# A change to a kernel

A Trainium2 kernel in raw Bass. Each change is traced through the code before it is run; then its result is given, and at the end why.

## The inputs

From the reference program:

~~~python
kernel_name = 'mk_macaron_d1_jaxref_r8_92c561'
_drawn_inputs = setup_inputs
def setup_inputs(seed: int=0):
    np.random.seed(seed)
    _w = jnp.asarray
    def _L0_attn_setup():
        import jax, jax.numpy as jnp
        import numpy as np
        B, L, D_INNER, N_STATE, DT_RANK = (2, 128, 256, 16, 64)
        key = jax.random.key(seed)
        k0, k1, k2, k3 = jax.random.split(key, 4)
        x = jax.random.normal(k0, (B, L, D_INNER), dtype=jnp.float32)
        W_x = jax.random.normal(k1, (DT_RANK + 2 * N_STATE, D_INNER), dtype=jnp.float32) * 0.02
        W_dt = jax.random.uniform(k2, (D_INNER, DT_RANK), minval=-0.1, maxval=0.1, dtype=jnp.float32)
        inv_dt_min = float(np.log(np.expm1(0.001)))
        inv_dt_max = float(np.log(np.expm1(0.1)))
        b_dt = jax.random.uniform(k3, (D_INNER,), minval=inv_dt_min, maxval=inv_dt_max, dtype=jnp.float32)
        A_log = jnp.log(jnp.broadcast_to(jnp.arange(1, N_STATE + 1, dtype=jnp.float32), (D_INNER, N_STATE)))
        D = jnp.ones((D_INNER,), dtype=jnp.float32)
        return {'x': x, 'W_x': W_x, 'W_dt': W_dt, 'b_dt': b_dt, 'A_log': A_log, 'D': D}
    _L0_attn_in = _L0_attn_setup()
    def _L0_ffn_setup():
        import jax, jax.numpy as jnp
        import numpy as np
        SEQ, BS, D, F, E = (128, 2, 256, 256, 8)
        key = jax.random.key(seed)
        ks = jax.random.split(key, 8)
        s = 0.02
        return {'hidden_states': jax.random.normal(ks[0], (SEQ, BS, D), jnp.float32), 'router_w': jax.random.normal(ks[1], (D, E), jnp.float32) * s, 'gate_w': jax.random.normal(ks[2], (E, D, F), jnp.float32) * s, 'up_w': jax.random.normal(ks[3], (E, D, F), jnp.float32) * s, 'down_w': jax.random.normal(ks[4], (E, F, D), jnp.float32) * s, 'shared_gate_w': jax.random.normal(ks[5], (D, F), jnp.float32) * s, 'shared_up_w': jax.random.normal(ks[6], (D, F), jnp.float32) * s, 'shared_down_w': jax.random.normal(ks[7], (F, D), jnp.float32) * s}
    _L0_ffn_in = _L0_ffn_setup()
    _d = {'L0_attn_x': _L0_attn_in['x'], 'L0_attn_W_x': _L0_attn_in['W_x'], 'L0_attn_W_dt': _L0_attn_in['W_dt'], 'L0_attn_b_dt': _L0_attn_in['b_dt'], 'L0_attn_A_log': _L0_attn_in['A_log'], 'L0_attn_D': _L0_attn_in['D'], 'L0_ffn_router_w': _L0_ffn_in['router_w'], 'L0_ffn_gate_w': _L0_ffn_in['gate_w'], 'L0_ffn_up_w': _L0_ffn_in['up_w'], 'L0_ffn_down_w': _L0_ffn_in['down_w'], 'L0_ffn_shared_gate_w': _L0_ffn_in['shared_gate_w'], 'L0_ffn_shared_up_w': _L0_ffn_in['shared_up_w'], 'L0_ffn_shared_down_w': _L0_ffn_in['shared_down_w']}
    _x0 = _d['L0_attn_x']
    _d['L0_attn_x'] = jax.random.normal(jax.random.fold_in(jax.random.key(seed), 1), (4, 512, 256), dtype=_x0.dtype)
    del _x0
    return _d
def setup_inputs(seed=0):
    import zlib
    import numpy as np
    out = dict(_drawn_inputs(seed))
    spreads = {'L0_attn_D': (1.0, 0.2)}
    factors = {'L0_attn_W_x': 4.722,
     'L0_attn_W_dt': 8.0,
     'L0_attn_b_dt': 7.197,
     'L0_attn_A_log': 6.79,
     'L0_ffn_router_w': 8.0,
     'L0_ffn_gate_w': 8.0,
     'L0_ffn_up_w': 8.0,
     'L0_ffn_down_w': 8.0,
     'L0_ffn_shared_gate_w': 4.54,
     'L0_ffn_shared_up_w': 4.483,
     'L0_ffn_shared_down_w': 4.482}
    for name, (base, spread) in spreads.items():
        noise = np.random.default_rng([zlib.crc32(name.encode()), seed]).standard_normal(out[name].shape)
        drawn = base * np.exp(spread * noise) if base else spread * noise
        out[name] = jnp.asarray(drawn.astype(out[name].dtype))
    for name, factor in factors.items():
        out[name] = (out[name] * factor).astype(out[name].dtype)
    return out
~~~

## The kernel

This version passes the check below. Parts that the changes do not touch are left out, as marked.

~~~python
from contextlib import ExitStack
import concourse.bass as bass
from concourse import mybir
ALU = mybir.AluOpType
ACT = mybir.ActivationFunctionType
AX = mybir.AxisListType
F32 = mybir.dt.float32
BF16 = mybir.dt.bfloat16
I32 = mybir.dt.int32
U32 = mybir.dt.uint32
P = 128
LN_EPS = 1e-5
def macaron_kernel(nc, x, w_xT, w_dtT, b_dt, a_log, d_skip, router_w, gate_w, up_w, down_w,
                   sh_gate_w, sh_up_w, sh_down_w, out):
    BATCH, L, D = x.shape
    E, _, F = gate_w.shape
    R = w_dtT.shape[0]
    N = a_log.shape[1]
    KC = D // P
    LT = L // P
    GT = BATCH * LT
    TOK = GT * P
# ... lines 23 to 25 left out
    SHARED = E
# ... lines 27 to 31 left out
    with ExitStack() as ctx:
        def sb(name, shape, dt=F32):
            return ctx.enter_context(nc.sbuf_tensor(name, shape, dt))
        def sem(name):
            return ctx.enter_context(nc.semaphore(name))
        x_sb = sb("x_sb", [P, GT, D])
        xn = sb("xn", [P, GT, D])
        xnT = sb("xnT", [P, KC, TOK])
        w_gu = sb("w_gu", [P, KC, E + 1, 2 * F])
        w_dn = sb("w_dn", [P, KC, E + 1, D])
        w_rt = sb("w_rt", [P, KC, E])
        w_x = sb("w_x", [P, KC, R + 3 * 2 * N])
        w_dt = sb("w_dt", [R, D])
        b_sb = sb("b_sb", [P, KC])
        d_sb = sb("d_sb", [P, KC])
# ... lines 47 to 49 left out
        dt_sb = sb("dt_sb", [P, KC, TOK])
        dtx = sb("dtx", [P, KC, TOK])
        bc_parts = sb("bc_parts", [96, TOK], BF16)
        ident = sb("ident", [P, P])
        before = sb("before", [P, P], BF16)
        ones = sb("ones", [P, P], BF16)
        pick = sb("pick", [96, 2 * N], BF16)
# ... lines 57 to 74 left out
        n_tiles = sb("n_tiles", [P, E])
        tiles_upto = sb("tiles_upto", [P, E])
        ones_e = sb("ones_e", [P, E])
        start_e = sb("start_e", [P, 2, E])
        slot_m = sb("slot_m", [P, 4, E, GT])
        slot_f = sb("slot_f", [P, GT])
        slot = sb("slot", [P, GT], U32)
        past = sb("past", [P, NR, E])
        expert_f = sb("expert_f", [P, NR])
        expert = sb("expert", [P, NR], I32)
        xg = sb("xg", [P, 4, D])
        tt = sb("tt", [P, 2, 4, P])
        th = sb("th", [P, 2, F])
        q_sb = sb("q_sb", [P, 2, F])
        h_sb = sb("h_sb", [P, 2, F])
        y_sb = sb("y_sb", [P, 4, D])
        da = sb("da", [P, 2, KC, L])
        dbx = sb("dbx", [P, 2, KC, L])
        hs = sb("hs", [P, 2, KC, L])
        gs = sb("gs", [P, 2, KC, L])
        c_sb = sb("c_sb", [P, 2, L])
# ... lines 96 to 114 stand in the diff
        router_in = sem("router_in")
        shared_in = sem("shared_in")
        experts_in = sem("experts_in")
        zeros_set = sem("zeros_set")
        zeros_out = sem("zeros_out")
        consts = sem("consts")
        pool_chain = sem("pool_chain")
        dve_chain = sem("dve_chain")
        ln_stats, ln_rstd, ln_xn, ln_tp, ln_xnT = (sem(f"ln_{s}") for s in ("stats", "rstd", "xn", "tp", "xnT"))
        rt_logits, rt_top, rt_exp, rt_onehot, rt_count, rt_read, rt_slot, rt_expert, rt_scaled, rt_scattered = (
            sem(f"rt_{s}") for s in ("logits", "top", "exp", "onehot", "count", "read", "slot", "expert", "scaled",
                                     "scattered"))
        sh_gu, sh_tanh, sh_mul, sh_hidden, sh_y, sh_x = (
            sem(f"sh_{s}") for s in ("gu", "tanh", "mul", "hidden", "y", "x"))
        ff_gu, ff_tanh, ff_mul, ff_hidden, ff_tp, ff_tpc, ff_y, ff_yc = (
            sem(f"ff_{s}") for s in ("gu", "tanh", "mul", "hidden", "tp", "tpc", "y", "yc"))
        ff_in = [sem(f"ff_in{u}") for u in range(4)]
        ff_out = [sem(f"ff_out{u}") for u in range(4)]
# ... lines 133 to 144 stand in the diff
        @block.sync
        def _(sp):
            def rows_of(b):
                return slice(b * LT, (b + 1) * LT)
            for b in range(BATCH):
                sp.dma_start(x_sb[:, rows_of(b), :], x_rows[:, rows_of(b), :]).then_inc(x_in[b], 16)
                if b == 0:
                    sp.dma_start(w_rt[:], router_w.rearrange("(k p) e -> p k e", p=P)).then_inc(router_in, 16)
            sp.dma_start(w_gu[:, :, SHARED, 0:F], sh_gate_w.rearrange("(k p) f -> p k f", p=P)).then_inc(shared_in, 16)
            sp.dma_start(w_gu[:, :, SHARED, F:], sh_up_w.rearrange("(k p) f -> p k f", p=P)).then_inc(shared_in, 16)
            sp.dma_start(w_dn[:, :, SHARED, :], sh_down_w.rearrange("(k p) f -> p k f", p=P)).then_inc(shared_in, 16)
            sp.wait_ge(zeros_set, 1)
            sp.dma_start(sorted_rows.rearrange("(j p) d -> p j d", p=P),
                         zero_row[:].unsqueeze(1).to_broadcast([P, NR, D])).then_inc(zeros_out, 16)
            for k in range(KC):
                for w, lo in ((gate_w, 0), (up_w, F)):
                    sp.dma_start(w_gu[:, k, 0:E, lo:lo + F],
                                 w[:, k * P:(k + 1) * P, :].rearrange("e p f -> p e f")).then_inc(experts_in, 16)
                sp.dma_start(w_dn[:, k, 0:E, :],
                             down_w[:, k * P:(k + 1) * P, :].rearrange("e p f -> p e f")).then_inc(experts_in, 16)
            sp.dma_start(w_x[:, :, 0:R], w_xT[:, 0:R].rearrange("(k p) r -> p k r", p=P)).then_inc(small_in, 16)
            for c in range(3):
                sp.dma_start(w_x[:, :, R + c * 2 * N:R + (c + 1) * 2 * N],
                             w_xT[:, R:].rearrange("(k p) r -> p k r", p=P)).then_inc(small_in, 16)
            sp.dma_start(w_dt[:], w_dtT).then_inc(small_in, 16)
            sp.dma_start(b_sb[:], b_dt).then_inc(small_in, 16)
            sp.dma_start(d_sb[:], d_skip).then_inc(small_in, 16)
# ... lines 172 to 198 left out
        def _(pool):
            chain = [0]
            def link(ins):
                chain[0] += 1
                ins.then_inc(pool_chain, 1)
                pool.wait_ge(pool_chain, chain[0])
# ... lines 205 to 232 left out
            def scatter(r):
# ... lines 234 to 236 left out
                for i in range(GT):
                    if i % LT == 0:
                        pool.wait_ge(rt_scaled, BATCH * r + i // LT + 1)
                    nc.gpsimd.indirect_dma_start(
                        out=sorted_rows, out_offset=bass.IndirectOffsetOnAxis(ap=slot[:, i:i + 1], axis=0),
                        in_=xn[:, i, :], in_offset=None).then_inc(rt_scattered, 16)
            def gather(r):
                for u in range(4):
                    pool.wait_ge(ff_out[u], 16 * uses(u) * (r + 1))
                for i in range(GT):
                    nc.gpsimd.indirect_dma_start(
                        out=xn[:, i, :], out_offset=None, in_=expert_out,
                        in_offset=bass.IndirectOffsetOnAxis(ap=slot[:, i:i + 1], axis=0)).then_inc(back_in[i], 16)
            def scan(b):
                def step(n0, i2=0):
                    s = N * b + n0 + i2
                    pool.wait_ge(sc_h, KC * s + KC)
                    pool.wait_ge(sc_cc, s + 1)
                    if not (b == 0 and n0 < 2):
                        pool.wait_ge(sc_tp, s - 1)
                    u = n0 % 2
# ... lines 258 to 269 stand in the diff
            gather(0)
            for b in range(BATCH):
                rstd_of(1, b)
            for b in range(BATCH):
                scan(b)
# ... lines 275 to 278 left out
        def _(act):
            def ln_copies(c, b):
                for q in range(2 * b, 2 * b + 2):
                    act.wait_ge(ln_tp, (GT // 2) * c + q + 1)
                    src = (T, Y)[q % 2][:, :].rearrange("p (i k t) -> p i k t", i=2, k=KC)
                    dst = xnT[:, :, 2 * q * P:(2 * q + 2) * P].rearrange("p k (i t) -> p i k t", i=2)
                    nc.scalar.activation(dst, src, ACT.Copy).then_inc(ln_xnT, 1)
            def shared(r):
                for u in range(2 * BATCH * r, 2 * BATCH * (r + 1)):
                    act.wait_ge(sh_gu, u + 1)
                    if u >= 2:
                        act.wait_ge(sh_mul, u - 1)
                    nc.scalar.activation(sh_th[:, u % 2], (H[0], T)[u % 2][:, :], ACT.Tanh, scale=0.5).then_inc(sh_tanh, 1)
            def routed(r):
                def tanh(j0, i4=0):
# ... lines 294 to 296 left out
                    nc.scalar.activation(th[:, j0 % 2], H[j0 % 2][:, 0:F], ACT.Tanh, scale=0.5).then_inc(ff_tanh, 1)
                def copy(j0, i4=0, lo=0, hi=4):
                    act.wait_ge(ff_tp, TS * r + j0 + 2 + i4)
                    nc.scalar.activation(tt[:, (j0 + 1) % 2, lo:hi], T[:, lo * P:hi * P].rearrange("p (a t) -> p a t", t=P),
                                         ACT.Copy).then_inc(ff_tpc, 1)
                copy(-1, lo=2)
                tanh(0)
                copy(0, lo=2)
                tanh(1)
                copy(1)
                with nc.Fori(0, NR - 6, 4, engines=[nc.scalar.engine]) as i4:
                    for j0 in range(2, 6):
                        tanh(j0, i4)
                        copy(j0, i4)
                tanh(NR - 1)
                copy(NR - 1, hi=2)
                copy(NR, hi=2)
# ... lines 314 to 334 stand in the diff
                    s = N * b + n0 + i2
                    u = n0 % 2
                    if not (b == 0 and n0 < 2):
                        act.wait_ge(sc_h, KC * (s - 1))
                    for k in range(KC):
                        nc.scalar.activation(da[:, u, k], dt_sb[:, k, lo:lo + L], ACT.Exp,
                                             scale=a_neg[:, k, bass.ds(n0 + i2, 1)]).then_inc(sc_da, 1)
# ... lines 342 to 354 stand in the diff
            shared(0)
            routed(0)
            act.wait_ge(a_log_in, 16)
# ... lines 358 to 367 stand in the diff
            for b in range(BATCH):
                ln_copies(2, b)
            route(1)
            shared(1)
            routed(1)
        @block.tensor
        def _(pe):
            def ln_transposes(c, b):
                for q in range(2 * b, 2 * b + 2):
                    pe.wait_ge(ln_xn, GT * c + 2 * q + 2)
                    if q >= 2:
                        pe.wait_ge(ln_xnT, (GT // 2) * c + q - 1)
                    dst = (T, Y)[q % 2]
                    for i in range(2):
                        for k in range(KC):
                            last = nc.tensor.transpose(dst[:, (i * KC + k) * P:(i * KC + k + 1) * P],
                                                       xn[:, 2 * q + i, k * P:(k + 1) * P], ident[:])
# ... lines 385 to 390 stand in the diff
                        last = nc.tensor.matmul(LG[:, i, :], xnT[:, k, i * P:(i + 1) * P], w_rt[:, k, :],
                                                start=(k == 0), stop=(k == KC - 1))
                last.then_inc(rt_logits, 1)
# ... lines 394 to 427 stand in the diff
                    pe.wait_ge(ff_tpc, TS * r + j0 + 1 + i4)
                    if j0 >= 2:
                        pe.wait_ge(ff_hidden, NR * r + j0 - 1 + i4)
                    for k in range(KC):
                        last = nc.tensor.matmul(H[j0 % 2][:, :], tt[:, j0 % 2, 2 + k], w_gu[:, k, bass.ds(e, 1), :].squeeze(1),
                                                start=(k == 0), stop=(k == KC - 1))
                    last.then_inc(ff_gu, 1)
                def turn(j0, i4=0):
                    if j0 >= 0:
                        pe.wait_ge(ff_tpc, TS * r + j0 + 1 + i4)
                    if j0 >= 1:
                        pe.wait_ge(ff_hidden, NR * r + j0 + i4)
                        for k in range(KC):
                            last = nc.tensor.transpose(T[:, k * P:(k + 1) * P], h_sb[:, (j0 - 1) % 2, k * P:(k + 1) * P], ident[:])
                    if j0 + 1 < NR:
                        u = (j0 + 1) % 4
                        pe.wait_ge(ff_in[u], 16 * (uses(u) * r + (j0 + 1) // 4 + 1) + 4 * i4)
                        for k in range(KC):
                            last = nc.tensor.transpose(T[:, (2 + k) * P:(3 + k) * P], xg[:, u, k * P:(k + 1) * P], ident[:])
                    last.then_inc(ff_tp, 1)
                def down(j0, i4=0):
                    e = pe.value_load(expert[0:1, bass.ds(j0 + i4, 1)], min_val=0, max_val=E - 1)
                    pe.wait_ge(ff_tpc, TS * r + j0 + 3 + i4)
                    pe.wait_ge(ff_yc, 1 + NR * r + j0 + i4)
                    for k in range(KC):
                        last = nc.tensor.matmul(Y[:, 0:D], tt[:, j0 % 2, k], w_dn[:, k, bass.ds(e, 1), :].squeeze(1),
                                                start=(k == 0), stop=(k == KC - 1))
                    last.then_inc(ff_y, 1)
# ... lines 456 to 459 left out
                pe.wait_ge(sh_x, GT * (r + 1))
                gate_up(0)
                turn(0)
                gate_up(1)
                turn(1)
                with nc.Fori(0, NR - 6, 4, engines=[nc.tensor.engine]) as i4:
                    for j0 in range(2, 6):
                        gate_up(j0, i4)
                        turn(j0, i4)
                        down(j0 - 2, i4)
                gate_up(NR - 1)
                turn(NR - 1)
                down(NR - 3)
# ... lines 473 to 502 stand in the diff
                        for i in range(LT):
# ... lines 504 to 523 stand in the diff
                    if b > 0 and c != 1:
                        route(c // 2, b - 1)
                if c != 1:
                    route(c // 2, BATCH - 1)
            pe.wait_ge(consts, 1)
            pe.wait_ge(router_in, 16)
            normalised(0)
            pe.wait_ge(shared_in, 16 * 3)
# ... lines 532 to 546 stand in the diff
            shared(1)
            routed(1)
        @block.vector
        def _(dve):
            chain = [0]
            def link(ins):
                chain[0] += 1
                ins.then_inc(dve_chain, 1)
                dve.wait_ge(dve_chain, chain[0])
            def stats_of(c, b):
                for i in range(LT * b, LT * (b + 1)):
                    last = nc.vector.bn_stats(stats[:, i], x_sb[:, i, :])
                link(last)
                for i in range(LT * b, LT * (b + 1)):
                    last = nc.vector.bn_aggr(mv[:, i], stats[:, i])
                last.then_inc(ln_stats, 1)
            def normalise(c, b):
                dve.wait_ge(ln_stats, BATCH * c + b + 1)
                dve.wait_ge(ln_rstd, BATCH * c + b + 1)
                for i in range(LT * b, LT * (b + 1)):
                    nc.vector.tensor_scalar(xn[:, i], x_sb[:, i, :], mv[:, i, 0:1], rstd[:, i:i + 1],
                                            ALU.subtract, ALU.mult).then_inc(ln_xn, 1)
            def route(r):
                dve.wait_ge(rt_logits, BATCH * (r + 1))
                nc.vector.tensor_reduce(top[:], LG, AX.X, ALU.max).then_inc(rt_top, 1)
# ... lines 572 to 579 left out
                flat = "p e i -> p (e i)"
# ... lines 581 to 585 left out
                nc.vector.tensor_tensor(slot_m[:, 1], slot_m[:, 0], RANK, ALU.add).then_inc(rt_read, 1)
# ... lines 587 to 595 left out
                link(nc.vector.tensor_scalar(score[:, 1], score[:, 0], 1.0, None, ALU.add))
                link(nc.vector.reciprocal(score[:, 2], score[:, 1]))
                dve.wait_ge(ln_tp, (GT // 2) * (2 * r + 1))
                for i in range(GT):
                    last = nc.vector.tensor_scalar(xn[:, i], xn[:, i], score[:, 2, i:i + 1], None, ALU.mult)
                    if i % LT == LT - 1:
                        last.then_inc(rt_scaled, 1)
                link(nc.vector.tensor_tensor(past[:], tiles_upto[:].unsqueeze(1).to_broadcast([P, NR, E]),
                                             tile_no[:].unsqueeze(2).to_broadcast([P, NR, E]), ALU.is_le))
                link(nc.vector.tensor_reduce(expert_f[:], past[:], AX.X, ALU.add))
                nc.vector.tensor_scalar(expert[:], expert_f[:], float(E - 1), None, ALU.min).then_inc(rt_expert, 1)
            def shared(r):
                for c2 in range(BATCH):
                    for fo in range(KC):
                        u = 2 * BATCH * r + 2 * c2 + fo
                        dve.wait_ge(sh_tanh, u + 1)
                        nc.vector.scalar_tensor_tensor(out=sh_q[:, fo], in0=sh_th[:, fo], scalar=1.0, in1=(H[0], T)[fo][:, :],
                                                       op0=ALU.add, op1=ALU.mult).then_inc(sh_mul, 1)
                        dve.wait_ge(sh_mul, u + 1)
                        nc.vector.tensor_tensor(sh_h[:, c2 % 2, fo], sh_q[:, fo], (H[1], Y)[fo][:, :], ALU.mult).then_inc(sh_hidden, 1)
# ... lines 616 to 622 stand in the diff
                    u = j0 % 2
                    dve.wait_ge(ff_tanh, NR * r + j0 + 1 + i4)
                    nc.vector.scalar_tensor_tensor(out=q_sb[:, u], in0=th[:, u], scalar=1.0, in1=H[u][:, 0:F],
                                                   op0=ALU.add, op1=ALU.mult).then_inc(ff_mul, 1)
# ... lines 627 to 629 left out
                    nc.vector.tensor_tensor(h_sb[:, u], q_sb[:, u], H[u][:, F:], ALU.mult).then_inc(ff_hidden, 1)
                def result(j0, i4=0):
# ... lines 632 to 635 left out
                    nc.vector.tensor_copy(y_sb[:, u], Y[:, 0:D]).then_inc(ff_yc, 1)
# ... lines 637 to 640 left out
                with nc.Fori(0, NR - 10, 4, engines=[nc.vector.engine]) as i4:
# ... lines 642 to 648 left out
            def combine(r, b):
                if b == 0:
                    dve.wait_ge(sh_x, GT * (r + 1))
                for i in range(LT * b, LT * (b + 1)):
# ... lines 653 to 690 stand in the diff
                    for k in range(KC):
                        dve.wait_ge(sc_dbx, s + 1)
                        if not (b == 0 and n0 < 2):
# ... lines 694 to 715 stand in the diff
                    rows = x_sb[:, b * LT:(b + 1) * LT, k * P:(k + 1) * P]
                    nc.vector.tensor_tensor(rows, rows, YA[k][:, :].rearrange("p (i d) -> p i d", i=LT), ALU.add).then_inc(sc_x, 1)
            nc.vector.memset(first[:], 0.0).then_inc(ff_yc, 1)
            dve.wait_ge(consts, 1)
            for b in range(BATCH):
                dve.wait_ge(x_in[b], 16)
                stats_of(0, b)
                if b > 0:
                    normalise(0, b - 1)
            normalise(0, BATCH - 1)
# ... lines 726 to 742 stand in the diff
            dve.wait_ge(sc_x, KC * BATCH)
            stats_of(2, BATCH - 1)
            normalise(2, BATCH - 1)
            route(1)
# ... lines 747 to 750 left out
_NAMES = ['x', 'W_x', 'W_dt', 'b_dt', 'A_log', 'D', 'router_w', 'gate_w', 'up_w', 'down_w',
# ... lines 752 to 773 left out
~~~

## The check

Each version is built for the chip and then run in the instruction-level simulator with its race detector on. The run must end, and the outputs must be finite and agree with the reference within bounds. A version can fail by a data race, a semaphore race, a deadlock, NaN or inf, wrong values, a read of memory that it has not written, or a refusal by the build. The simulator fills memory that was never written with NaN and refuses most reads of bytes that still belong to an earlier tile.

## Change 1, to the kernel above

~~~diff
--- before.py
+++ after.py
@@ -96,19 +96,21 @@
         sh_th = hs[:, 0]
         sh_q = hs[:, 1]
         sh_h = gs
-        rank_sb = c_sb[0:R, 0, :]
-        split_r = da[:, 0, 0, :]
-        sp_abs, sp_exp, sp_w, sp_ln = dbx[:, 0], dbx[:, 1], hs[:, 0], hs[:, 1]
-        sp_max, sp_tmp = gs[:, 0], gs[:, 1]
-        mid_part = c_sb[:, 1, :].bitcast(BF16)[:, 0:L]
+        sp_exp = xg[:].rearrange("p a d -> p (a d)").rearrange("p (k t) -> p k t", k=KC)
+        sp_ln = y_sb[:].rearrange("p a d -> p (a d)").rearrange("p (k t) -> p k t", k=KC)
+        rank_sb = tt[0:R, 0].rearrange("p a t -> p (a t)")
+        split_r = tt[:, 1].rearrange("p a t -> p (a t)")
+        mid_part = th[:].rearrange("p a f -> p (a f)").bitcast(BF16)[:, 0:L]
         bank = [ctx.enter_context(nc.psum_tensor(f"bank{i}", [P, 512], F32)) for i in range(8)]
         H = bank[0:2]
         T, Y = bank[2], bank[3]
-        PB, PC = bank[4], bank[5]
+        PB = (bank[4], H[0])
+        PC = (bank[5], H[1])
         YA = bank[6:8]
-        LG = H[0][:, 0:GT * E].rearrange("p (i e) -> p i e", e=E)
-        RANK = Y[:, 0:E * GT].rearrange("p (e i) -> p e i", e=E)
-        COUNT = Y[:, E * GT:2 * E * GT].rearrange("p (e i) -> p e i", e=E)
+        YS = bank[4:6]
+        LG = YS[0][:, 0:GT * E].rearrange("p (i e) -> p i e", e=E)
+        RANK = YS[1][:, 0:E * GT].rearrange("p (e i) -> p e i", e=E)
+        COUNT = YS[1][:, E * GT:2 * E * GT].rearrange("p (e i) -> p e i", e=E)
         x_in = [sem(f"x_in{b}") for b in range(BATCH)]
         small_in = sem("small_in")
         a_log_in = sem("a_log_in")
@@ -133,12 +135,14 @@
         back_in = [sem(f"back_in{i}") for i in range(GT)]
         back_x = sem("back_x")
         a_ready = sem("a_ready")
-        pj_bc, pj_hi, pj_split, pj_rank, pj_rankc, pj_z, pj_abs, pj_exp, pj_w, pj_ln, pj_max, pj_dt, pj_dtx, pj_xd = (
-            sem(f"pj_{s}") for s in ("bc", "hi", "split", "rank", "rankc", "z", "abs", "exp", "w", "ln", "max",
+        pj_bc, pj_hi, pj_split, pj_rank, pj_rankc, pj_z, pj_abs, pj_exp, pj_w, pj_tmp, pj_ln, pj_max, pj_dt, pj_dtx, pj_xd = (
+            sem(f"pj_{s}") for s in ("bc", "hi", "split", "rank", "rankc", "z", "abs", "exp", "w", "tmp", "ln", "max",
                                      "dt", "dtx", "xd"))
         sc_b, sc_c, sc_cc, sc_da, sc_dbx, sc_h, sc_g, sc_tp, sc_x = (
             sem(f"sc_{s}") for s in ("b", "c", "cc", "da", "dbx", "h", "g", "tp", "x"))
         done = sem("done")
+        def pj_banks(b):
+            return YA if b == 0 else (T, Y)
         block = ctx.enter_context(nc.Block())
         def uses(u):
             return len(range(u, NR, 4))
@@ -258,12 +262,17 @@
                     nc.gpsimd.tensor_tensor(gs[:, u], hs[:, u], c_sb[:, u].unsqueeze(1).to_broadcast([P, KC, L]),
                                             ALU.mult).then_inc(sc_g, 1)
                 step(0)
+                step(1)
+                with nc.Fori(0, 5, 2, engines=[nc.gpsimd.engine]) as i2:
+                    step(2, i2)
+                    step(3, i2)
                 if b > 0:
                     rstd_of(2, b - 1)
-                step(1)
-                with nc.Fori(0, N - 3, 2, engines=[nc.gpsimd.engine]) as i2:
-                    step(2, i2)
-                    step(3, i2)
+                with nc.Fori(0, 5, 2, engines=[nc.gpsimd.engine]) as i2:
+                    step(8, i2)
+                    step(9, i2)
+                step(14)
+                step(15)
             for b in range(BATCH):
                 rstd_of(0, b)
             scatter(0)
@@ -314,21 +323,23 @@
             def route(r):
                 act.wait_ge(rt_top, r + 1)
                 nc.scalar.activation(score[:, 0], top[:], ACT.Exp, scale=-1.0).then_inc(rt_exp, 1)
-            def project(b):
-                    ts = slice(b * L, (b + 1) * L)
-                    act.wait_ge(pj_bc, b + 1)
-                    nc.scalar.activation(bc_parts[:, ts], T[0:96, :], ACT.Copy).then_inc(pj_hi, 1)
-                    act.wait_ge(pj_rank, b + 1)
-                    nc.scalar.activation(rank_sb, H[0][0:R, :], ACT.Copy).then_inc(pj_rankc, 1)
-                    for k in range(KC):
-                        act.wait_ge(pj_z, KC * b + k + 1)
-                        if b > 0 and k == 0:
-                            act.wait_ge(pj_dt, KC * b)
-                        nc.scalar.activation(sp_abs[:, k], (H[1], Y)[k][:, :], ACT.Abs, bias=b_sb[:, k:k + 1]).then_inc(pj_abs, 1)
-                    act.wait_ge(pj_abs, KC * (b + 1))
-                    nc.scalar.activation(sp_exp, sp_abs, ACT.Exp, scale=-1.0).then_inc(pj_exp, 1)
-                    act.wait_ge(pj_w, b + 1)
-                    nc.scalar.activation(sp_ln, sp_w, ACT.Ln).then_inc(pj_ln, 1)
+            def project_bc(b):
+                ts = slice(b * L, (b + 1) * L)
+                act.wait_ge(pj_bc, b + 1)
+                nc.scalar.activation(bc_parts[:, ts], pj_banks(b)[0][0:96, :], ACT.Copy).then_inc(pj_hi, 1)
+                act.wait_ge(pj_rank, b + 1)
+                nc.scalar.activation(rank_sb, pj_banks(b)[1][0:R, :], ACT.Copy).then_inc(pj_rankc, 1)
+            def project_exp(b):
+                for k in range(KC):
+                    act.wait_ge(pj_z, KC * b + k + 1)
+                    if b > 0:
+                        act.wait_ge(pj_dt, b)
+                    nc.scalar.activation(sp_exp[:, k], pj_banks(b)[k][:, :], ACT.Abs, bias=b_sb[:, k:k + 1]).then_inc(pj_abs, 1)
+                act.wait_ge(pj_abs, KC * (b + 1))
+                nc.scalar.activation(sp_exp, sp_exp, ACT.Exp, scale=-1.0).then_inc(pj_exp, 1)
+            def project_ln(b):
+                act.wait_ge(pj_tmp, b + 1)
+                nc.scalar.activation(sp_ln, sp_ln, ACT.Ln).then_inc(pj_ln, 1)
             def scan(b):
                 lo = b * L
                 def step(n0, i2=0):
@@ -342,13 +353,27 @@
                     act.wait_ge(sc_c, s + 1)
                     if not (b == 0 and n0 < 2):
                         act.wait_ge(sc_g, s - 1)
-                    nc.scalar.activation(c_sb[:, u], PC[:, :], ACT.Copy).then_inc(sc_cc, 1)
-                act.wait_ge(pj_dt, KC * BATCH)
+                    nc.scalar.activation(c_sb[:, u], PC[u][:, :], ACT.Copy).then_inc(sc_cc, 1)
+                act.wait_ge(pj_dt, b + 1)
                 step(0)
                 step(1)
-                with nc.Fori(0, N - 3, 2, engines=[nc.scalar.engine]) as i2:
+                with nc.Fori(0, 3, 2, engines=[nc.scalar.engine]) as i2:
                     step(2, i2)
                     step(3, i2)
+                if b + 1 < BATCH:
+                    project_bc(b + 1)
+                with nc.Fori(0, 3, 2, engines=[nc.scalar.engine]) as i2:
+                    step(6, i2)
+                    step(7, i2)
+                if b + 1 < BATCH:
+                    project_exp(b + 1)
+                with nc.Fori(0, 3, 2, engines=[nc.scalar.engine]) as i2:
+                    step(10, i2)
+                    step(11, i2)
+                step(14)
+                if b + 1 < BATCH:
+                    project_ln(b + 1)
+                step(15)
             for b in range(BATCH):
                 ln_copies(0, b)
             route(0)
@@ -358,10 +383,13 @@
             nc.scalar.activation(a_exp[:], a_in[:], ACT.Exp).then_inc(a_ready, 1)
             act.wait_ge(a_ready, 1)
             nc.scalar.activation(a_neg[:], a_exp[:], ACT.Copy, scale=-1.0).then_inc(a_ready, 1)
-            for b in range(BATCH):
-                ln_copies(1, b)
-            for b in range(BATCH):
-                project(b)
+            ln_copies(1, 0)
+            project_bc(0)
+            ln_copies(1, 1)
+            project_exp(0)
+            ln_copies(1, 2)
+            project_ln(0)
+            ln_copies(1, 3)
             act.wait_ge(a_ready, 2)
             for b in range(BATCH):
                 scan(b)
@@ -385,6 +413,9 @@
                     last.then_inc(ln_tp, 1)
             def route(r, b):
                 c = 2 * r
+                if r == 1 and b == 0:
+                    pe.wait_ge(sc_dbx, N * BATCH)
+                    pe.wait_ge(sc_cc, N * BATCH)
                 pe.wait_ge(ln_xnT, (GT // 2) * c + 2 * b + 2)
                 for i in range(LT * b, LT * (b + 1)):
                     for k in range(KC):
@@ -394,34 +425,36 @@
             def count(r):
                 pe.wait_ge(rt_onehot, r + 1)
                 flat = onehot[:].rearrange("p e i -> p (e i)")
-                nc.tensor.matmul(Y[:, 0:E * GT], before[:], flat, start=True, stop=True)
-                nc.tensor.matmul(Y[:, E * GT:2 * E * GT], ones[:], flat, start=True, stop=True).then_inc(rt_count, 1)
+                nc.tensor.matmul(YS[1][:, 0:E * GT], before[:], flat, start=True, stop=True)
+                nc.tensor.matmul(YS[1][:, E * GT:2 * E * GT], ones[:], flat, start=True, stop=True).then_inc(rt_count, 1)
             def shared(r):
-                for c2 in range(BATCH):
-                    rhs = [xnT[:, k, c2 * L:(c2 + 1) * L] for k in range(KC)]
-                    for fo in range(KC):
-                        u = 2 * BATCH * r + 2 * c2 + fo
-                        if fo == 0 and c2 == 0:
-                            pe.wait_ge(rt_onehot, r + 1)
-                        if fo == 0 and c2 > 0:
-                            pe.wait_ge(sh_x, GT * r + LT * c2)
-                        if fo == 1 and c2 == 0:
-                            pe.wait_ge(rt_read, r + 1)
-                        for w, dst in ((0, (H[0], T)[fo]), (F, (H[1], Y)[fo])):
-                            for k in range(KC):
-                                last = nc.tensor.matmul(dst[:, :], w_gu[:, k, SHARED, w + fo * P:w + (fo + 1) * P], rhs[k],
-                                                        start=(k == 0), stop=(k == KC - 1))
-                        last.then_inc(sh_gu, 1)
-                        if c2 == 0 and fo == 0:
-                            count(r)
-                    pe.wait_ge(sh_hidden, 2 * BATCH * r + 2 * c2 + 2)
-                    for q in range(LT):
+                def gate_up(b, fo):
+                    if b > 0:
+                        pe.wait_ge(sh_hidden, 2 * (BATCH * r + b - 1) + fo + 1)
+                    for w, dst in ((0, (H[0], T)[fo]), (F, (H[1], Y)[fo])):
+                        for k in range(KC):
+                            last = nc.tensor.matmul(dst[:, :], w_gu[:, k, SHARED, w + fo * P:w + (fo + 1) * P],
+                                                    xnT[:, k, b * L:(b + 1) * L], start=(k == 0), stop=(k == KC - 1))
+                    last.then_inc(sh_gu, 1)
+                def down(b):
+                    pe.wait_ge(sh_hidden, 2 * (BATCH * r + b + 1))
+                    if b == 0:
+                        pe.wait_ge(rt_read, r + 1)
+                    for q in range(LT * b, LT * (b + 1)):
                         if q >= 2:
-                            pe.wait_ge(sh_x, GT * r + LT * c2 + q - 1)
+                            pe.wait_ge(sh_x, GT * r + q - 1)
                         for k in range(KC):
-                            last = nc.tensor.matmul(H[q % 2][:, 0:D], sh_h[:, c2 % 2, k, q * P:(q + 1) * P], w_dn[:, k, SHARED, :],
-                                                    start=(k == 0), stop=(k == KC - 1))
+                            last = nc.tensor.matmul(YS[q % 2][:, 0:D], sh_h[:, b % 2, k, (q % LT) * P:(q % LT + 1) * P],
+                                                    w_dn[:, k, SHARED, :], start=(k == 0), stop=(k == KC - 1))
                         last.then_inc(sh_y, 1)
+                for b in range(BATCH):
+                    gate_up(b, 0)
+                    if b == 0:
+                        count(r)
+                    gate_up(b, 1)
+                    if b > 0:
+                        down(b - 1)
+                down(BATCH - 1)
             def routed(r):
                 def gate_up(j0, i4=0):
                     e = pe.value_load(expert[0:1, bass.ds(j0 + i4, 1)], min_val=0, max_val=E - 1)
@@ -473,30 +506,40 @@
                 turn(NR)
                 down(NR - 2)
                 down(NR - 1)
-            def project(b):
+            def project_bc(b):
                 lo = b * L
                 pe.wait_ge(ln_xnT, GT // 2 + 2 * b + 2)
-                if b > 0:
-                    pe.wait_ge(pj_split, b)
+                if b == 1:
+                    pe.wait_ge(ln_xnT, GT)
+                if b > 1:
                     pe.wait_ge(pj_max, KC * b)
                 for k in range(KC):
-                    last = nc.tensor.matmul(T[0:96, :], w_x[:, k, R:], xnT[:, k, lo:lo + L], start=(k == 0), stop=(k == KC - 1))
+                    last = nc.tensor.matmul(pj_banks(b)[0][0:96, :], w_x[:, k, R:], xnT[:, k, lo:lo + L], start=(k == 0), stop=(k == KC - 1))
                 last.then_inc(pj_bc, 1)
+            def project_rank(b):
+                lo = b * L
                 for k in range(KC):
-                    last = nc.tensor.matmul(H[0][0:R, :], w_x[:, k, 0:R], xnT[:, k, lo:lo + L], start=(k == 0), stop=(k == KC - 1))
+                    last = nc.tensor.matmul(pj_banks(b)[1][0:R, :], w_x[:, k, 0:R], xnT[:, k, lo:lo + L], start=(k == 0), stop=(k == KC - 1))
                 last.then_inc(pj_rank, 1)
+            def project_z(b):
                 pe.wait_ge(pj_rankc, b + 1)
+                pe.wait_ge(pj_split, b + 1)
                 for k in range(KC):
-                    nc.tensor.matmul((H[1], Y)[k][:, :], w_dt[:, k * P:(k + 1) * P], rank_sb, start=True, stop=True).then_inc(pj_z, 1)
+                    nc.tensor.matmul(pj_banks(b)[k][:, :], w_dt[:, k * P:(k + 1) * P], rank_sb, start=True, stop=True).then_inc(pj_z, 1)
+            def spread(b, n0, i2=0):
+                s = N * b + n0 + i2
+                u = n0 % 2
+                if n0 + N * b == 0:
+                    pe.wait_ge(pj_split, 1)
+                if n0 == 0 and b > 0:
+                    pe.wait_ge(pj_split, b + 1)
+                for dst, m, used, signal in ((PB[u], 0, sc_dbx, sc_b), (PC[u], N, sc_cc, sc_c)):
+                    if not (b == 0 and n0 < 2):
+                        pe.wait_ge(used, s - 1)
+                    nc.tensor.matmul(dst[:, :], pick[:, bass.ds(m + n0 + i2, 1)].to_broadcast([96, P]),
+                                     bc_parts[:, b * L:(b + 1) * L], start=True, stop=True).then_inc(signal, 1)
             def scan(b):
                 lo = b * L
-                def spread(n0, i2=0):
-                    s = N * b + n0 + i2
-                    for dst, m, used, signal in ((PB, 0, sc_dbx, sc_b), (PC, N, sc_cc, sc_c)):
-                        if not (b == 0 and n0 == 0):
-                            pe.wait_ge(used, s)
-                        nc.tensor.matmul(dst[:, :], pick[:, bass.ds(m + n0 + i2, 1)].to_broadcast([96, P]), bc_parts[:, lo:lo + L],
-                                         start=True, stop=True).then_inc(signal, 1)
                 def add(n0, i2=0):
                     pe.wait_ge(sc_g, N * b + n0 + 1 + i2)
                     for k in range(KC):
@@ -504,20 +547,32 @@
                             last = nc.tensor.matmul(YA[k][:, i * P:(i + 1) * P], gs[:, n0 % 2, k, i * P:(i + 1) * P], ident[:],
                                                     start=False, stop=(n0 == N - 1), is_transpose=True, skip_group_check=True)
                     last.then_inc(sc_tp, 1)
-                spread(0)
-                spread(1)
+                def rounds(n0, count):
+                    with nc.Fori(0, count - 1, 2, engines=[nc.tensor.engine]) as i2:
+                        for u in range(2):
+                            add(n0 + u, i2)
+                            spread(b, n0 + u + 3, i2)
                 if b > 0:
                     pe.wait_ge(sc_x, KC * b)
+                pe.wait_ge(pj_xd, b + 1)
                 for k in range(KC):
                     for i in range(LT):
                         nc.tensor.matmul(YA[k][:, i * P:(i + 1) * P], xnT[:, k, lo + i * P:lo + (i + 1) * P], ident[:],
                                          start=(i == 0), stop=False, is_transpose=True, skip_group_check=True)
-                with nc.Fori(0, N - 3, 2, engines=[nc.tensor.engine]) as i2:
-                    for u in range(2):
-                        spread(2 + u, i2)
-                        add(u, i2)
-                add(N - 2)
-                add(N - 1)
+                rounds(0, 4)
+                if b + 1 < BATCH:
+                    project_bc(b + 1)
+                    project_rank(b + 1)
+                rounds(4, 4)
+                if b + 1 < BATCH:
+                    project_z(b + 1)
+                rounds(8, 4)
+                add(12)
+                spread(b, 15)
+                for u in range(3):
+                    add(13 + u)
+                    if b + 1 < BATCH:
+                        spread(b + 1, u)
             def normalised(c):
                 for b in range(BATCH):
                     ln_transposes(c, b)
@@ -532,15 +587,17 @@
             shared(0)
             routed(0)
             pe.wait_ge(ff_yc, 1 + NR)
-            normalised(1)
             pe.wait_ge(small_in, 16 * 7)
-            pe.wait_ge(ln_xnT, GT)
-            for b in range(BATCH):
-                project(b)
-            pe.wait_ge(pj_split, BATCH)
-            pe.wait_ge(pj_max, KC * BATCH)
-            pe.wait_ge(pj_xd, BATCH)
+            ln_transposes(1, 0)
+            project_bc(0)
+            project_rank(0)
+            ln_transposes(1, 1)
+            project_z(0)
+            for b in range(2, BATCH):
+                ln_transposes(1, b)
             pe.wait_ge(consts, 2)
+            for n in range(3):
+                spread(0, n)
             for b in range(BATCH):
                 scan(b)
             normalised(2)
@@ -616,7 +673,7 @@
                     for q in range(LT):
                         i = LT * c2 + q
                         dve.wait_ge(sh_y, GT * r + i + 1)
-                        nc.vector.scalar_tensor_tensor(out=x_sb[:, i], in0=H[q % 2][:, 0:D], scalar=0.25, in1=x_sb[:, i],
+                        nc.vector.scalar_tensor_tensor(out=x_sb[:, i], in0=YS[q % 2][:, 0:D], scalar=0.25, in1=x_sb[:, i],
                                                        op0=ALU.mult, op1=ALU.add).then_inc(sh_x, 1)
             def routed(r):
                 def hidden(j0, i4=0):
@@ -653,38 +710,42 @@
                     dve.wait_ge(back_in[i], 16 * (r + 1))
                     nc.vector.scalar_tensor_tensor(out=x_sb[:, i], in0=xn[:, i], scalar=0.25, in1=x_sb[:, i],
                                                    op0=ALU.mult, op1=ALU.add).then_inc(back_x, 1)
-            def project(b):
-                    ts = slice(b * L, (b + 1) * L)
-                    dve.wait_ge(pj_hi, b + 1)
-                    link(nc.vector.tensor_tensor(split_r[0:96], T[0:96, :], bc_parts[:, ts], ALU.subtract))
-                    nc.vector.tensor_copy(bc_parts[32:64, ts], split_r[32:64])
-                    link(nc.vector.tensor_copy(mid_part[64:96], split_r[64:96]))
-                    nc.vector.tensor_tensor(bc_parts[64:96, ts], split_r[64:96], mid_part[64:96], ALU.subtract).then_inc(pj_split, 1)
-                    dve.wait_ge(pj_exp, b + 1)
-                    nc.vector.tensor_scalar(sp_w, sp_exp, 1.0, None, ALU.add).then_inc(pj_w, 1)
-                    for k in range(KC):
-                        nc.vector.tensor_scalar(sp_max[:, k], (H[1], Y)[k][:, :], b_sb[:, k:k + 1], 0.0, ALU.add, ALU.max).then_inc(pj_max, 1)
-                    dve.wait_ge(pj_w, b + 1)
-                    link(nc.vector.scalar_tensor_tensor(out=sp_tmp, in0=sp_w, scalar=-1.0, in1=sp_exp, op0=ALU.add, op1=ALU.subtract))
-                    dve.wait_ge(pj_max, KC * (b + 1))
-                    link(nc.vector.tensor_tensor(sp_tmp, sp_max, sp_tmp, ALU.subtract))
-                    dve.wait_ge(pj_ln, b + 1)
-                    nc.vector.tensor_tensor(dt_sb[:, :, ts], sp_ln, sp_tmp, ALU.add).then_inc(pj_dt, KC)
-                    dve.wait_ge(pj_dt, KC * (b + 1))
-                    nc.vector.tensor_tensor(dtx[:, :, ts], dt_sb[:, :, ts], xnT[:, :, ts], ALU.mult).then_inc(pj_dtx, 1)
-                    dve.wait_ge(pj_dtx, b + 1)
-                    for k in range(KC):
-                        last = nc.vector.tensor_scalar(xnT[:, k, ts], xnT[:, k, ts], d_sb[:, k:k + 1], None, ALU.mult)
-                    last.then_inc(pj_xd, 1)
+            def project_split(b):
+                ts = slice(b * L, (b + 1) * L)
+                dve.wait_ge(pj_hi, b + 1)
+                link(nc.vector.tensor_tensor(split_r[0:96], pj_banks(b)[0][0:96, :], bc_parts[:, ts], ALU.subtract))
+                nc.vector.tensor_copy(bc_parts[32:64, ts], split_r[32:64])
+                link(nc.vector.tensor_copy(mid_part[64:96], split_r[64:96]))
+                nc.vector.tensor_tensor(bc_parts[64:96, ts], split_r[64:96], mid_part[64:96], ALU.subtract).then_inc(pj_split, 1)
+            def project_w(b):
+                ts = slice(b * L, (b + 1) * L)
+                dve.wait_ge(pj_exp, b + 1)
+                nc.vector.tensor_scalar(sp_ln, sp_exp, 1.0, None, ALU.add).then_inc(pj_w, 1)
+                for k in range(KC):
+                    nc.vector.tensor_scalar(dt_sb[:, k, ts], pj_banks(b)[k][:, :], b_sb[:, k:k + 1], 0.0, ALU.add, ALU.max).then_inc(pj_max, 1)
+                dve.wait_ge(pj_w, b + 1)
+                nc.vector.scalar_tensor_tensor(out=sp_exp, in0=sp_ln, scalar=-1.0, in1=sp_exp, op0=ALU.add, op1=ALU.subtract).then_inc(pj_tmp, 1)
+                dve.wait_ge(pj_max, KC * (b + 1))
+                dve.wait_ge(pj_tmp, b + 1)
+                link(nc.vector.tensor_tensor(dt_sb[:, :, ts], dt_sb[:, :, ts], sp_exp, ALU.subtract))
+            def project_dt(b):
+                ts = slice(b * L, (b + 1) * L)
+                dve.wait_ge(pj_ln, b + 1)
+                nc.vector.tensor_tensor(dt_sb[:, :, ts], dt_sb[:, :, ts], sp_ln, ALU.add).then_inc(pj_dt, 1)
+                dve.wait_ge(pj_dt, b + 1)
+                nc.vector.tensor_tensor(dtx[:, :, ts], dt_sb[:, :, ts], xnT[:, :, ts], ALU.mult).then_inc(pj_dtx, 1)
+                dve.wait_ge(pj_dtx, b + 1)
+                for k in range(KC):
+                    last = nc.vector.tensor_scalar(xnT[:, k, ts], xnT[:, k, ts], d_sb[:, k:k + 1], None, ALU.mult)
+                last.then_inc(pj_xd, 1)
+            def product(b, n0, i2=0):
+                s = N * b + n0 + i2
+                dve.wait_ge(sc_b, s + 1)
+                if not (b == 0 and n0 < 2):
+                    dve.wait_ge(sc_h, KC * (s - 1))
+                nc.vector.tensor_tensor(dbx[:, n0 % 2], dtx[:, :, b * L:(b + 1) * L],
+                                        PB[n0 % 2][:, :].unsqueeze(1).to_broadcast([P, KC, L]), ALU.mult).then_inc(sc_dbx, 1)
             def scan(b):
-                lo = b * L
-                def product(n0, i2=0):
-                    s = N * b + n0 + i2
-                    dve.wait_ge(sc_b, s + 1)
-                    if not (b == 0 and n0 < 2):
-                        dve.wait_ge(sc_h, KC * (s - 1))
-                    nc.vector.tensor_tensor(dbx[:, n0 % 2], dtx[:, :, lo:lo + L],
-                                            PB[:, :].unsqueeze(1).to_broadcast([P, KC, L]), ALU.mult).then_inc(sc_dbx, 1)
                 def states(n0, i2=0):
                     s = N * b + n0 + i2
                     u = n0 % 2
@@ -694,22 +755,34 @@
                             dve.wait_ge(sc_g, s - 1)
                         dve.wait_ge(sc_da, KC * s + k + 1)
                         nc.vector.tensor_tensor_scan(hs[:, u, k], da[:, u, k], dbx[:, u, k], 0.0, ALU.mult, ALU.add).then_inc(sc_h, 1)
-                        if k == 0 and n0 < N - 1:
-                            product(n0 + 1, i2)
-                product(0)
+                        if k == 0:
+                            if n0 < N - 1:
+                                product(b, n0 + 1, i2)
+                            elif b + 1 < BATCH:
+                                product(b + 1, 0)
+                def pairs(n0, count):
+                    with nc.Fori(0, count - 1, 2, engines=[nc.vector.engine]) as i2:
+                        states(n0, i2)
+                        states(n0 + 1, i2)
                 states(0)
+                states(1)
                 if b > 0:
                     add_y(b - 1)
                     dve.wait_ge(sc_x, KC * b)
                     stats_of(2, b - 1)
-                states(1)
-                with nc.Fori(0, N - 5, 2, engines=[nc.vector.engine]) as i2:
-                    states(2, i2)
-                    states(3, i2)
+                pairs(2, 6)
+                if b + 1 < BATCH:
+                    project_split(b + 1)
+                pairs(8, 2)
                 if b > 0:
                     normalise(2, b - 1)
-                states(N - 2)
-                states(N - 1)
+                pairs(10, 4)
+                if b + 1 < BATCH:
+                    project_w(b + 1)
+                states(14)
+                if b + 1 < BATCH:
+                    project_dt(b + 1)
+                states(15)
             def add_y(b):
                 dve.wait_ge(sc_tp, N * (b + 1))
                 for k in range(KC):
@@ -726,17 +799,20 @@
             route(0)
             shared(0)
             routed(0)
+            dve.wait_ge(small_in, 16 * 7)
             for b in range(BATCH):
                 combine(0, b)
                 dve.wait_ge(back_x, LT * (b + 1))
                 stats_of(1, b)
                 if b > 0:
                     normalise(1, b - 1)
+                if b == 2:
+                    project_split(0)
+                if b == 3:
+                    project_w(0)
             normalise(1, BATCH - 1)
-            dve.wait_ge(small_in, 16 * 7)
-            for b in range(BATCH):
-                project(b)
-            dve.wait_ge(pj_dtx, BATCH)
+            project_dt(0)
+            product(0, 0)
             for b in range(BATCH):
                 scan(b)
             add_y(BATCH - 1)
~~~

### Trace

1. Hunks in order.
- Aliases: `sp_exp` moves to `xg`, `sp_ln` to `y_sb`, `rank_sb` and `split_r` to `tt`, `mid_part` to `th`. `PB` = banks 4 and 0, `PC` = banks 5 and 1; `YS` = banks 4, 5 holds `LG`, `RANK`, `COUNT`.
- Semaphores: `pj_tmp` is new; `pj_banks` is `YA` for b=0, else (T, Y).
- Pool: scan loop split, `rstd_of(2, b-1)` after step 7.
- - ACT: `project` in three parts, placed between the `ln_copies(1, b)` calls and inside the scan.
- PE: `route` gains two waits; `shared` pipelines `gate_up` and `down`; projection and `spread` are interleaved with `add`.
- DVE: shared result reads `YS`; `project` in three parts; `product` crosses batches.

2. Sizes, with BATCH=4, L=512, KC=2, LT=4, GT=16, N=16, R=64. `xg` and `y_sb` hold 4·256 = 1024 fp32 = KC·L. `tt[:, 0]` holds 4·128 = 512 = L. `th` holds 512 fp32, 1024 as bf16, and `[0:L]` fits. No buffer is added. `LG` takes 128 columns, `RANK` and `COUNT` 256 together, each within a bank.

3. Do the borrowed buffers still hold live data? `y_sb` is read by the output DMAs. `gather` waits `ff_out[u]` for all uses, and DVE meets `back_in[i]` in `combine` before `project_w(0)` writes `sp_ln`. `xg` is last read by transposes signalled on `ff_tp`, which ACT waits before `project_exp`. `tt` is last read by `down(NR - 1)`; `pj_rank`, from a later matmul, precedes ACT's write of `rank_sb`, and matmuls complete in program order by the Trainium skill's tensor page. `th` is last read by DVE itself. For r=1, ACT has met `pj_dt` 4 before tanh writes `th`. The code that refills `xg` is left out; the printed `scatter` path that feeds it runs after DVE's scan.

4. Shared, banks. `gate_up(0, 0)` no longer waits `rt_onehot`; it writes H, and `LG` has left H. `gate_up(b, fo)` waits `sh_hidden` ≥ 2(4r+b−1)+fo+1, exactly the hidden of (b−1, fo), the last reader of those banks. `down(0)` overwrites `LG` and `RANK`; `pe.wait_ge(rt_read, r + 1)` covers both. For q ≥ 2, `sh_x` ≥ 16r+q−1 means result q−2 is read. DVE's `YS[q % 2]` uses local q, and LT is even, so the parity agrees. The index `(q % LT) * P` suits a 512-wide `sh_h`.

5. Shared, progress. PE issues gu(0,0), count, gu(0,1), gu(1,0) on `sh_hidden` 1, gu(1,1) on 2, then down(0). DVE does two hiddens and then waits for `sh_y` 1, which down(0) supplies. Hidden for b=2 rewrites `sh_h[0]` only after DVE has met the `sh_y` values of batch 1, later than down(0). The last `down(3)` waits for all hiddens, so T and Y are free for `routed`.

6. First projection. DVE at b=1 runs `normalise(1, 0)`; PE transposes, and ACT copies to `ln_xnT` 10; PE writes YA[0] and YA[1]. ACT copies both. At b=2 DVE runs `normalise(1, 1)`, then `project_split(0)` on `pj_hi` 1. `project_z(0)` waits `pj_rankc` 1 and `pj_split` 1, so both YA banks have been read. ACT's `ln_copies(1, 1)` needs only `normalise(1, 1)`, so `pj_exp` comes. At b=3 DVE passes `normalise(1, 2)` and `project_w(0)`, ACT takes `ln_copies(1, 2)` and the Ln. DVE does `normalise(1, 3)`, then `project_dt(0)`. No cycle.

7. In-place arithmetic. `sp_ln` = exp+1; `sp_exp` becomes (`sp_ln`−1)−`sp_exp` after `pj_w`; Ln overwrites `sp_ln` only after `pj_tmp`. `dt_sb` = max − correction, linked, plus ln. That is the former formula. ACT's next write of `sp_exp` waits `pj_dt` ≥ b, now incremented by 1, and every waiter uses b or b+1.

8. Spread slots. `spread` s writes PB[s%2] when `sc_dbx` ≥ s−1, so product s−2 is done; the same holds for `sc_cc`. `rounds(0, 4)` has i2 = 0, 2: adds 0–3, spreads 3–6. `rounds(4, 4)`: adds 4–7, spreads 7–10. `rounds(8, 4)`: adds 8–11, spreads 11–14. Then add 12, spread 15, adds 13–15 with next spreads 0–2. Each appears once. DVE: 0, 1, 2–7, 8–9, 10–13, 14, 15. ACT: 0, 1, 2–5, 6–9, 10–13, 14, 15. Pool: 0, 1, 2–7, 8–13, 14, 15. All cover sixteen.

9. Mid-scan deadlock, b=0? ACT blocks after step 5 on `pj_bc`. PE needs adds to 3 and spread 6 (`sc_dbx` 5, `sc_cc` 5): all available. DVE blocks after states 7, whose product 8 needs spread 8, hence add 5 and `sc_cc` 7: ACT step 6, already past its block. `project_z` follows add 7 and spread 10, which needs product 8, made inside states 7. ACT step 9 needs `sc_h` 16, states 7. Then `pj_z` frees `project_exp`. DVE's `project_w` follows states 13, needing ACT step 13, before ACT's Ln. ACT step 14 precedes `project_ln`, so states 14 can run, then `project_dt`; ACT step 15 follows `project_ln`.

10. Batch crossing. `product(1, 0)`, inside states 15, waits `sc_b` 17. `spread(1, 0)` follows add 13 and needs `sc_dbx` 15, `sc_cc` 15: steps up to 14. Closed. `spread(1, 2)` needs `sc_dbx` 17 and `sc_cc` 17; ACT step 16 needs `pj_dt` 2, `sc_h` 30 and `sc_g` 15, all reachable. PE then waits `sc_x` 2, from `add_y(0)` after states(1) of batch 1, whose product 2 already has its spread. Pool's step 2 there needs `sc_tp` 17, only after that; DVE's states(1) needs only `sc_g` 16. `normalise(2, 0)` after states 9 waits for `rstd_of`, which Pool issues after step 7 with `stats_of` done.

11. T/Y reuse. `project_bc(1)` waits `ln_xnT` 16; later batches wait `pj_max` 2b, which follows ACT's Abs reads through `pj_exp`. YA seeding for b=0 waits `pj_xd` 1, after DVE's `pj_max` reads. In `rank_sb`, the old z matmuls are behind ACT's own `pj_z` waits. `xnT` is scaled after `pj_z`, so PE has read it.

12. Collisions: could ACT and DVE meet in one bank? Abs precedes `pj_exp` precedes the max; the hi copy precedes the split; the rank copy uses the other bank. PB and PC are separate banks.

13. Round 1. `route(1, 0)` waits `sc_dbx` 64 and `sc_cc` 64 before `LG` lands in bank 4; those also free H and bank 5. `add` has waited for all `sc_g`, so `hs` is free for tanh.

14. Operands: `tt`-based matmul input has 64 partitions at 0, matching `w_dt`; DVE slices at 32 and 64 pair with the same starts. `small_in` is waited by DVE before `b_sb`; ACT gets it through `pj_z`.

15. Nothing found fails. The riskiest access is `project_z` overwriting the banks that hold the unsplit B/C and rank, closed by `pe.wait_ge(pj_split, b + 1)` and `pj_rankc`. The residual risk is in left-out lines on `xg`. The forecast is a pass.

Verdict before the run: it passes the check (chance of passing: 88 in 100).

### Result

The version passed the check.

## Why change 1 passed

A near version failed with a data race:

~~~text
PsumBankConflict: PSUM bank conflict (core 0): PE WRITE(bank6) and the earlier DVE READ(bank6) both use PSUM bank 6, partitions 0-31, and nothing orders them: the earlier instruction is DVE instruction #539 and engine PE is only synchronized with DVE instructions through #538.
Prior Instruction I-5520 : DVE TensorTensor wait:S[sc_tp]>=64 out=[dt.float32@x_sb_set+3072:[[4096, 128], [256, 4], [1, 128]]] in=[dt.float32@x_sb_set+3072:[[4096, 128], [256, 4], [1, 128]], dt.float32@bank6_set:[[512, 128], [1, 512]]] op=AluOpType.add  update:S[sc_x]++1
[cut]
~~~

From that version to this one:

~~~diff
--- before.py
+++ after.py
@@ -109,7 +109,7 @@
         YA = bank[6:8]
         YS = bank[4:6]
-        LG = YA[0][:, 0:GT * E].rearrange("p (i e) -> p i e", e=E)
-        RANK = YA[1][:, 0:E * GT].rearrange("p (e i) -> p e i", e=E)
-        COUNT = YA[1][:, E * GT:2 * E * GT].rearrange("p (e i) -> p e i", e=E)
+        LG = YS[0][:, 0:GT * E].rearrange("p (i e) -> p i e", e=E)
+        RANK = YS[1][:, 0:E * GT].rearrange("p (e i) -> p e i", e=E)
+        COUNT = YS[1][:, E * GT:2 * E * GT].rearrange("p (e i) -> p e i", e=E)
         x_in = [sem(f"x_in{b}") for b in range(BATCH)]
         small_in = sem("small_in")
@@ -414,4 +414,7 @@
             def route(r, b):
                 c = 2 * r
+                if r == 1 and b == 0:
+                    pe.wait_ge(sc_dbx, N * BATCH)
+                    pe.wait_ge(sc_cc, N * BATCH)
                 pe.wait_ge(ln_xnT, (GT // 2) * c + 2 * b + 2)
                 for i in range(LT * b, LT * (b + 1)):
@@ -423,6 +426,6 @@
                 pe.wait_ge(rt_onehot, r + 1)
                 flat = onehot[:].rearrange("p e i -> p (e i)")
-                nc.tensor.matmul(YA[1][:, 0:E * GT], before[:], flat, start=True, stop=True)
-                nc.tensor.matmul(YA[1][:, E * GT:2 * E * GT], ones[:], flat, start=True, stop=True).then_inc(rt_count, 1)
+                nc.tensor.matmul(YS[1][:, 0:E * GT], before[:], flat, start=True, stop=True)
+                nc.tensor.matmul(YS[1][:, E * GT:2 * E * GT], ones[:], flat, start=True, stop=True).then_inc(rt_count, 1)
             def shared(r):
                 def gate_up(b, fo):
@@ -436,4 +439,6 @@
                 def down(b):
                     pe.wait_ge(sh_hidden, 2 * (BATCH * r + b + 1))
+                    if b == 0:
+                        pe.wait_ge(rt_read, r + 1)
                     for q in range(LT * b, LT * (b + 1)):
                         if q >= 2:
~~~

Round 1's router logits are where this change could most easily have broken. `add_y` for the last batch reads `YA`, banks 6 and 7, after `sc_tp` 64. On PE, the last printed wait on those reads is `pe.wait_ge(sc_x, KC * b)`, at most 6, while the final reads raise `sc_x` to 7 and 8. Besides `sc_dbx` and `sc_cc`, `route(1, 0)` itself then waits only for batch 0's `ln_xnT`; PE issues it after the transposes of batch 1, and batches 0 and 1 were both normalised during the scan.

The near version put `LG` in `YA[0]`. Its message matches: DVE #539 waits `sc_tp` 64, reads bank6 and adds into x_sb+3072, which is row 12, batch 3, k=0. PE is ordered only through #538.

This version puts `LG` in `YS[0]` (bank 4) and `RANK` and `COUNT` in `YS[1]` (bank 5). Their last scan readers are `product` and ACT's C copy. `pe.wait_ge(sc_dbx, N * BATCH)` and `pe.wait_ge(sc_cc, N * BATCH)`, both 64, order PE after them. As `down` writes the same banks, this version also adds `pe.wait_ge(rt_read, r + 1)`, although the `sh_hidden` wait before it is already met by DVE instructions that follow `route(r)`.

The rule comes from the message and the Trainium skill's PSUM page: two engines' accesses to one bank and quadrant must be ordered.

On a chip. No chip run of this version is shown, and a pass in the simulator leaves that open.

The trace in hindsight. Step 13 has the access that decided it: `LG` lands in bank 4, whose last scan readers PE is ordered after, and not in `YA`. Step 4 closes the reuse by `down`. No step set PE's round-1 write against `add_y`'s pending read of `YA`, the near version's fault; step 15 ranked `project_z` riskiest instead.

Two steps overstate with "only". Step 10: "states(1) needs only `sc_g` 16"; it also waits for `sc_dbx` and `sc_da`, and its `product` waits for `sc_b`. Step 6: "needs only `normalise(1, 1)`"; its transposes also wait for `ln_xnT` 9 and 10. Neither alters the outcome.

Step 3 left the refill of `xg` open because the code is left out; the pass settles that for the simulator.

To carry over. When a PSUM scratch view moves to another bank, list that bank's last readers in every round, including a trailing read after the loop, and find the wait, the writer's own or through another engine, that orders the writer after each of them.
